# A change to a kernel

A Trainium2 kernel in raw Bass. Each change is traced through the code before it is run; then its result is given, and at the end why.

## The inputs

From the reference program:

~~~python
kernel_name = 'mk_decoder_preln_d1_seqx_r4_5d173c'
~~~

The reference program's inputs, by name, type and shape:

~~~text
x: float32 [8, 512, 256]
ctx_1024: float32 [8, 64, 256]
L0_attn_Wqa: float32 [256, 64]
L0_attn_Wqb: float32 [64, 256]
L0_attn_Wkva: float32 [256, 32]
L0_attn_Wkvb: float32 [32, 128]
L0_attn_Wout: float32 [256, 256]
L0_attn_bout: float32 [256]
L0_xattn_wq: float32 [256, 1024]
L0_xattn_wk: float32 [256, 1024]
L0_xattn_wv: float32 [256, 1024]
L0_xattn_wo: float32 [1024, 256]
L0_xattn_bo: float32 [256]
L0_xattn_w1: float32 [256, 1024]
L0_xattn_b1: float32 [1024]
L0_xattn_w2: float32 [1024, 256]
L0_xattn_b2: float32 [256]
L0_xattn_ln1_g: float32 [256]
L0_xattn_ln1_b: float32 [256]
L0_xattn_ln2_g: float32 [256]
L0_xattn_ln2_b: float32 [256]
L0_ffn_W1: float32 [1024, 256]
L0_ffn_b1: float32 [1024]
L0_ffn_W2: float32 [256, 1024]
L0_ffn_b2: float32 [256]
~~~

## The kernel

This version passes the check below. Parts that the changes do not touch are left out, as marked.

~~~python
from collections import namedtuple
from contextlib import ExitStack
import numpy as np
import concourse.bass as bass
from concourse import mybir
F32 = mybir.dt.float32
F32R = mybir.dt.float32r
BF16 = mybir.dt.bfloat16
ALU = mybir.AluOpType
ACT = mybir.ActivationFunctionType
AX_X = mybir.AxisListType.X
P = 128
B = 8
S = 512
TT = S // P
E = 256
C = E // P
H = 16
KVH = 4
G = H // KVH
D = E // H
# ... lines 22 to 24 left out
XH = 16
XD = 64
XI = XH * XD
XT = XI // P
# ... lines 29 to 34 left out
PAIRS = [(0, 0), (0, 1), (0, 2), (1, 0), (1, 1), (2, 0)]
PARTS = 3
SROWS = len(PAIRS) * D
MROWS = 3
SPLIT = 512
# ... lines 40 to 53 left out
    sums = np.zeros((XT, P, 32), np.float32)
# ... lines 55 to 65 left out
def project_programs(nc, sems, a, scr):
    with ExitStack() as ctx:
        def sb(name, shape, dt):
            return ctx.enter_context(nc.sbuf_tensor("p1_" + name, shape, dt))
# ... lines 70 to 76 stand in the diff
        NOUT = 3 * 16
        KW = KVH * D
        ident = sb("ident", [P, P], F32)
# ... lines 80 to 88 left out
        eps = sb("eps", [P, TT], F32)
        minus_half = sb("minus_half", [P, TT], F32)
        x = sb("x", [P, 2, TT, E], F32)
        stats = sb("stats", [P, 2, TT, 6], F32)
        mv = sb("mv", [P, 2, TT, 2], F32)
        var = sb("var", [P, 2, TT], F32)
        rstd = sb("rstd", [P, 2, TT], F32)
# ... lines 96 to 112 left out
        zeroed = sem("zeroed")
# ... lines 114 to 118 left out
        pool_step = sem("pool_step")
# ... lines 120 to 140 left out
        released = sem("released")
# ... lines 142 to 291 left out
        def gpsimd(pool, behind):
            def rsqrt(k):
                pool.wait_ge(stats_ready, 1)
                pool.sem_inc(stats_ready, -1)
                nc.gpsimd.tensor_tensor(var[:, k], mv[:, k, :, 1], eps[:, :], ALU.add).then_inc(pool_step, 1)
                pool.wait_ge(pool_step, 1)
                pool.sem_inc(pool_step, -1)
                nc.gpsimd.tensor_tensor(rstd[:, k], var[:, k], minus_half[:, :], ALU.pow).then_inc(rstd_ready, 1)
            def pair(ahead):
                for step in range(RING):
                    rows = P if step % UNITS < 2 else KW
                    pool.wait_ge(turned, 1)
                    pool.sem_inc(turned, -1)
                    nc.gpsimd.tensor_tensor(rot[0:rows, step], xc[0:rows, step], xs[0:rows, step], ALU.add).then_inc(rot_ready, 1)
                    if ahead and step < 2:
                        rsqrt(step)
            for k in range(2):
                rsqrt(k)
            with pool.Fori(0, B // 2 - 1):
                pair(True)
            pair(False)
# ... lines 313 to 439 left out
            pe.sem_inc(XR_free, -2)
# ... lines 441 to 471 stand in the diff
        loaded = sem("loaded")
        minus_set = sem("minus_set")
        consts_pe = sem("consts_pe")
        q_in = [[sem(f"q_in{k}_{g}") for g in range(KVH)] for k in range(2)]
        kv_in = [[sem(f"kv_in{k}_{z}") for z in range(2)] for k in range(2)]
        A_ready = sem("A_ready")
        A_free = sem("A_free")
        dve_step = sem("dve_step")
        maxima_done = sem("maxima_done")
        pool_step = sem("pool_step")
# ... lines 482 to 497 left out
        AUNITS = [(3, 0, 1), (2, 0, 1), (3, 1, 1), (2, 1, 1), (1, 0, 2), (3, 2, 1), (2, 2, 1), (3, 3, 1), (2, 3, 1),
                  (1, 2, 2), (0, 0, 4)]
        AB = 4
# ... lines 501 to 503 left out
        def place(s, turn=True):
            return s + 1 if turn and s >= TURN else s
# ... lines 506 to 530 stand in the diff
                sp.sem_inc(o_ready, -1)
                sp.dma_start(scr["o"][b, g], o[:, g % 2, :]).then_inc(o_out[g % 2], 16)
            def turn_over(done, o_group, fresh):
# ... lines 534 to 537 left out
                        load_keys(sp, b, k, g // 2)
# ... lines 539 to 545 stand in the diff
                    elif has_next:
                        maxima(1 - k, 0)
                    if g >= 1:
                        turn_over(b, g - 1, (b + 2, k, g - 1) if more else None)
                    elif not first:
# ... lines 551 to 556 stand in the diff
                else:
# ... lines 558 to 563 left out
            batch(1, 1, False, True, True)
            with sp.Fori(1, B // 2 - 1) as it:
# ... lines 566 to 580 stand in the diff
                nc.vector.tensor_copy(ident_b[:, :], ident[:, :])
                nc.vector.tensor_copy(mask_b[:, :], mask[:, S - P:S]).then_inc(consts_pe, 1)
            def maxima(g):
                for u, (i, r0, n) in enumerate(AUNITS):
                    bank, w, h = psA[(len(AUNITS) * g + u) % AB], P * (i + 1), g * G + r0
                    dve.wait_ge(A_ready, 1)
                    dve.sem_inc(A_ready, -1)
                    if n == 1:
                        nc.vector.tensor_tensor_reduce(out=bank[:, 0:w], in0=bank[:, 0:w], in1=mask[:, S - w:S], scale=1.0,
                                                       scalar=MASKED, op0=ALU.add, op1=ALU.max,
                                                       accum_out=mx[:, h, i:i + 1]).then_inc(A_free, 1)
                    else:
                        nc.vector.tensor_reduce(mx[:, h:h + n, i], bank[:, 0:n * w].rearrange("p (r k) -> p r k", r=n), AX_X,
                                                ALU.max).then_inc(A_free, 1)
            front({"constants": constants, "masks": masks})
            with dve.Fori(0, B):
# ... lines 597 to 605 stand in the diff
                                        ).then_inc(masked, 1)
            def split(g):
# ... lines 608 to 611 left out
                nc.gpsimd.tensor_copy(hi, rows).then_inc(pool_step, 1)
                pool.wait_ge(pool_step, 1)
                pool.sem_inc(pool_step, -1)
# ... lines 615 to 617 left out
                nc.gpsimd.tensor_copy(mid, mrem[:, :]).then_inc(pool_step, 1)
                pool.wait_ge(pool_step, 1)
                pool.sem_inc(pool_step, -1)
                nc.gpsimd.tensor_tensor(low, mrem[:, :], mid, ALU.subtract).then_inc(split_ready, 1)
            front({})
            weight, pieces = weight_splitter(nc, pool, stage, *split_sems, splits)
            done = [0]
            def weights(n):
                for _i in range(n):
# ... lines 627 to 633 stand in the diff
                        if j == TT - 1 and (g + AHEAD < KVH or has_next):
# ... lines 635 to 640 stand in the diff
            weights(EARLY)
            split(1)
            weights(EARLY)
            for b in range(SPLIT_BATCHES):
# ... lines 645 to 652 stand in the diff
                load_values(act, 1, 1, z)
            for i in range(2):
                act.sem_inc(o_out[i], 16)
            def out(g):
                act.wait_ge(O_ready, 1)
                act.sem_inc(O_ready, -1)
                act.wait_ge(o_out[g % 2], 16)
                act.sem_inc(o_out[g % 2], -16)
                nc.scalar.activation(o[:, g % 2, :], psO[:, :], ACT.Copy).then_inc(o_ready, 1)
            def maxima(bank, g):
                act.wait_ge(S_ready, 1)
                act.sem_inc(S_ready, -1)
                nc.scalar.activation(mrows[:, g, :], bank[0:MROWS * NG, 0:P], ACT.Copy).then_inc(exp_done, 1)
                act.drain().then_inc(m_ready, 1)
            def batch(first, has_next):
                for g in range(KVH):
                    turn = g + 1 < KVH or has_next
                    for s, (j, r0, n) in enumerate(SUNITS):
                        if turn and s == TURN:
                            maxima(psS[TURN % SB], (g + 1) % KVH)
                        w = widths[j]
# ... lines 674 to 680 stand in the diff
                        if s == OUT_AT and (g >= 1 or not first):
                            out((g - 1) % KVH)
            maxima(psS[0], 0)
            act.wait_ge(released, 1)
            act.sem_inc(released, -1)
            batch(True, True)
# ... lines 687 to 694 stand in the diff
                    pe.wait_ge(kv_in[k][g // 2], 16 * (len(PAIRS) + 1))
# ... lines 696 to 700 left out
                bank = psA[(len(AUNITS) * g + unit) % AB]
# ... lines 702 to 709 stand in the diff
            def maxima(bank, g):
                pe.wait_ge(split_ready, 1)
                pe.sem_inc(split_ready, -1)
                nc.tensor.matmul(bank[0:MROWS * NG, 0:P], msplit[:, g].rearrange("p i x -> p (i x)"), ident_b[:, :],
                                 start=True, stop=True).then_inc(S_ready, 1)
# ... lines 715 to 724 stand in the diff
                pe.wait_ge(masked, 1)
                pe.sem_inc(masked, -1)
# ... lines 727 to 734 stand in the diff
            def batch(k, first, has_next):
                used = [0 if first else WAITED - KVH * RING]
# ... lines 737 to 776 left out
            pe.wait_ge(minus_set, 1)
            pe.sem_inc(minus_set, -1)
            batch(0, True, True)
            batch(1, False, True)
            with pe.Fori(1, B // 2 - 1):
                batch(0, False, True)
# ... lines 783 to 811 stand in the diff
            units += [(S_, 1)] if t == 0 else []
            units += [(K_, t + 1, 0)] if follows else []
# ... lines 814 to 818 left out
            units += [(V_, t + 1, 0)] if follows else []
# ... lines 820 to 852 stand in the diff
        psKV = [ps(f"psKV{i}", [P, S]) for i in range(KV_BANKS)]
        psMN = [ps(f"psMN{i}", [P, S]) for i in range(MN_BANKS)]
        pools = {}
        bank = {}
# ... lines 857 to 861 left out
        const_in = sem("const_in")
        small_in = sem("small_in")
        cols_ready = sem("cols_ready")
        cols_done = sem("cols_done")
        cx_in = sem("cx_in")
        stage_in = [sem(f"stage_in{i}") for i in range(2)]
        stage_free = [sem(f"stage_free{i}") for i in range(2)]
        wo_in = sem("wo_in")
# ... lines 870 to 872 left out
        zeroed = sem("zeroed")
        pool_step = sem("pool_step")
        var_ready = sem("var_ready")
        rs_ready = sem("rs_ready")
        cn_ready = sem("cn_ready")
# ... lines 878 to 885 left out
        KV_free = sem("KV_free")
        MN_free = sem("MN_free")
# ... lines 888 to 901 left out
        n_out = [sem(f"n_out{z}") for z in range(BT)]
# ... lines 903 to 916 stand in the diff
                    if (t, z) == (NTILE - 3, BT - 1):
# ... lines 918 to 931 left out
                if t == 0:
                    sp.wait_ge(rden_ready, 1)
                    sp.sem_inc(rden_ready, -1)
                    sp.dma_start(scr["rden"].rearrange("b h t -> (b h) t"), sums[:, :]).then_inc(rden_out, 16)
                    behind["sums"]()
# ... lines 937 to 978 stand in the diff
# ... lines 979 to 983 left out
                    nc.scalar.activation(k2[:, cols], tile[:, :], ACT.Square).then_inc(KV_free, 1)
                    if i == 1:
                        act.drain().then_inc(k_ready, 1)
                elif u[0] == V_:
                    _, t, i = u
# ... lines 989 to 1011 left out
                elif u[0] == N_:
                    _, t, z, i = u
# ... lines 1014 to 1021 left out
                    nc.scalar.activation(nh[:, z, 2 * i:2 * i + 2, :].rearrange("p t n -> p (t n)"), tile[:, :],
# ... lines 1023 to 1029 stand in the diff
                dve.sem_inc(step, -1)
            def heads(x):
# ... lines 1032 to 1044 left out
            def ternary(tile, i, cc, nn):
# ... lines 1046 to 1048 left out
                nc.vector.engine_nop().then_inc(MN_free, 1)
                nc.vector.tensor_scalar(nthr[:, :], thr[:, :], -0.5, None, ALU.mult)
                stepped(nc.vector.tensor_scalar(half[:, :], thr[:, :], 0.5, None, ALU.mult))
                stepped(nc.vector.tensor_scalar(tern, stage[i], nthr[:, 0:1], None, ALU.is_lt))
# ... lines 1053 to 1071 stand in the diff
                last = nc.vector.tensor_scalar(cx[:, t, :], cx[:, t, :], mv[:, t, 0:1], rstd[:, t:t + 1], ALU.subtract, ALU.mult)
            last.then_inc(cn_ready, 1)
            for u in units:
# ... lines 1075 to 1080 left out
                                            ).then_inc(cn_parts, 1)
# ... lines 1082 to 1087 stand in the diff
                    if i == 0 and q == 0:
# ... lines 1089 to 1091 left out
                        nc.vector.tensor_tensor(wol[:, :, :], wo[:, :, :], woh[:, :, :].bitcast(F32), ALU.subtract).then_inc(wo_parts, 1)
                    dve.wait_ge(ternT_ready, 1)
                    dve.sem_inc(ternT_ready, -1)
                    if i == 0:
                        dst, src = w["t1"][:, :, 2 * q * P:(2 * q + 2) * P], tile[:, :].rearrange("p (c n) -> p c n", c=C)
                    else:
                        dst, src = w["t2"][:, 2 * q:2 * q + 2, :], tile[:, :].rearrange("p (t n) -> p t n", t=2)
# ... lines 1099 to 1110 left out
                elif u[0] == N_:
# ... lines 1112 to 1124 left out
                    if t == 0 and (z, i) == (1, 3):
                        dve.wait_ge(sums_in, 16)
                        dve.sem_inc(sums_in, -16)
# ... lines 1128 to 1155 stand in the diff
                        pe.sem_inc(cn_parts, -C)
# ... lines 1157 to 1213 left out
                if u in behind:
                    if u == (M_, NTILE - 1, 0, 1):
                        pe.wait_ge(KV_free, KV_BANKS)
                        pe.sem_inc(KV_free, -KV_BANKS)
                    behind[u]()
            pe.wait_ge(MN_free, MN_BANKS)
            pe.sem_inc(MN_free, -MN_BANKS)
# ... lines 1221 to 1232 stand in the diff
        Stage = namedtuple("Stage", "name kind first pair")
# ... lines 1234 to 1240 left out
        S_PAIR, A_PAIR = 0, 1
# ... lines 1242 to 1280 stand in the diff
        sums = psY[2 * S_PAIR]
        const_in = sem("const_in")
# ... lines 1283 to 1295 left out
        pool_step = sem("pool_step")
# ... lines 1297 to 1968 left out
                def close():
                    stage, m = held.pop(0)
                    finish(stage, m)
                    if stage is MLP and m == 0:
                        attention_rows()
                    transposes(finished, (stage.name, m))
# ... lines 1975 to 2005 left out
def decoder_block(nc, a, out):
    def dram(name, shape, dt=F32):
        return nc.dram_tensor(name, shape, dt).ap()
    scr = {"q": dram("q_parts", [3, D, B, H, S], BF16), "k": dram("k_parts", [3, B, D, KVH, S], BF16),
# ... lines 2010 to 2058 stand in the diff
    w = {name: (sb(name + "_hi", [P, k, n], F32R), sb(name + "_lo", [P, k, n], F32R))
# ... lines 2060 to 2063 left out
    vectors = (("bout", "L0_attn_bout", C), ("ln1_g", "L0_xattn_ln1_g", C), ("ln1_b", "L0_xattn_ln1_b", C),
# ... lines 2065 to 2067 left out
    w["all_columns"] = sb("columns", [P, w["ncols"]], F32)
    w["vectors"] = []
    at = 0
# ... lines 2071 to 2078 left out
def split_list(a, w, cw):
    some = SPLIT // P
    selectors = [(a["selectors"][t:t + some].rearrange("t p m -> p t m"), w["spread_sel"][:, t:t + some, :], None)
                 for t in range(0, XT, some)]
    def piece(at, n):
        return slice(at, min(at + SPLIT, n))
    return selectors + [(a[source][c * P:(c + 1) * P, piece(at, hi.shape[2])], hi[:, c, piece(at, hi.shape[2])], lo[:, c, piece(at, hi.shape[2])])
            for source, (hi, lo) in (("L0_xattn_wk", cw["wk"]), ("L0_xattn_wv", cw["wv"]),
                                     ("L0_attn_Wout", w["wout"]), ("L0_xattn_w1", w["w1"]), ("L0_xattn_w2", w["w2"]),
                                     ("L0_xattn_wq", w["wq"]))
            for c in range(hi.shape[1]) for at in range(0, hi.shape[2], SPLIT)]
def weight_splitter(nc, pool, stage, stage_in, hi_done, lo_done, splits):
    def staged(i):
        shape = splits[i][0].shape
# ... lines 2093 to 2098 left out
        _, hi, lo = splits[i]
# ... lines 2100 to 2137 left out
~~~

## The check

Each version is built for the chip and then run in the instruction-level simulator with its race detector on. The run must end, and the outputs must be finite and agree with the reference within bounds. A version can fail by a data race, a semaphore race, a deadlock, NaN or inf, wrong values, a read of memory that it has not written, or a refusal by the build. The simulator fills memory that was never written with NaN and refuses most reads of bytes that still belong to an earlier tile.

## Change 1, to the kernel above

~~~diff
--- before.py
+++ after.py
@@ -70,7 +70,7 @@
         def ps(name, shape):
             return ctx.enter_context(nc.psum_tensor("p1_" + name, shape, F32))
         def sem(name):
-            return sems.enter_context(nc.semaphore("p1_" + name))
+            return sems.new("p1_" + name)
         UNITS = 3
         RING = 2 * UNITS
         T0_AT = 3
@@ -441,31 +441,35 @@
         return Programs(sync, gpsimd, scalar, vector, tensor), released
 def attend_programs(nc, sems, a, scr, splits, split_sems, released):
     with ExitStack() as ctx:
-        def sb(name, shape, dt):
-            return ctx.enter_context(nc.sbuf_tensor("p2_" + name, shape, dt))
+        def sb(name, shape, dt, side="left"):
+            return ctx.enter_context(nc.sbuf_tensor("p2_" + name, shape, dt, side=side))
         def ps(name, shape):
             return ctx.enter_context(nc.psum_tensor("p2_" + name, shape, F32))
         def sem(name):
-            return sems.enter_context(nc.semaphore("p2_" + name))
+            return sems.new("p2_" + name)
         AHEAD = 2
         NG = G * TT
         widths = [S - P * j for j in range(TT)]
         starts = [G * sum(widths[:j]) for j in range(TT)]
-        probs = sb("probs", [P, 2, G * sum(widths)], F32)
-        o = sb("o", [P, 2, S], F32)
+        stage = [sb(f"stage{i}", [P, SPLIT], F32, "right") for i in range(2)]
+        qs_0 = sb("qs0", [P, H, S], BF16, "right")
+        ks_0 = sb("ks0", [P, KVH, S], BF16, "right")
+        v_0 = sb("v0", [P, KVH, TT, 2 * D], F32, "right")
+        probs_0 = sb("probs0", [P, G * sum(widths)], F32)
+        qs = [qs_0, sb("qs1", [P, H, S], BF16)]
+        ks = [ks_0, sb("ks1", [P, KVH, S], BF16)]
+        v = [v_0, sb("v1", [P, KVH, TT, 2 * D], F32)]
         ident = sb("ident", [P, P], F32)
         ident_b = sb("ident_b", [P, P], BF16)
         SB = 3
         mask = sb("mask", [P, S], F32)
         mask_b = sb("mask_b", [P, P], BF16)
-        qs = sb("qs", [P, 2, H, S], BF16)
-        ks = sb("ks", [P, 2, KVH, S], BF16)
-        v = sb("v", [P, 2, KVH, TT, 2 * D], F32)
         mx = sb("mx", [P, H, TT], F32)
         mrem = sb("mrem", [P, NG], F32)
         msplit = sb("msplit", [P, KVH, MROWS, NG], BF16)
         mrows = sb("mrows", [MROWS * NG, KVH, P], BF16)
-        stage = [sb(f"stage{i}", [P, SPLIT], F32) for i in range(2)]
+        probs = [probs_0, sb("probs1", [P, G * sum(widths)], F32)]
+        o = sb("o", [P, 2, S], F32)
         psA = [ps(f"psA{i}", [P, S]) for i in range(4)]
         psS = [ps(f"psS{i}", [P, S]) for i in range(SB)]
         psO = ps("psO", [P, S])
@@ -506,25 +510,25 @@
         def load_keys(queue, b, k, z):
             two = slice(z * KVH // 2, (z + 1) * KVH // 2)
             for row, (_, pk) in enumerate(PAIRS):
-                queue.dma_start(ks[row * D:(row + 1) * D, k, two].rearrange("p g t -> p (g t)"),
+                queue.dma_start(ks[k][row * D:(row + 1) * D, two].rearrange("p g t -> p (g t)"),
                                 scr["k"][pk, b, :, two].rearrange("d g t -> d (g t)")).then_inc(kv_in[k][z], 16)
         def load_values(queue, b, k, z):
             two = slice(z * KVH // 2, (z + 1) * KVH // 2)
-            queue.dma_start(v[:, k, two].rearrange("p g t n -> p (g t n)"),
+            queue.dma_start(v[k][:, two].rearrange("p g t n -> p (g t n)"),
                             scr["v"][b].rearrange("p (z n) -> p z n", z=2)[:, z]).then_inc(kv_in[k][z], 16)
-        def sync(sp, front):
+        def sync(sp, behind, front):
             def constants():
                 for dst, src in ((ident[:, :], a["ident"]), (mask[:, S - P:S], a["mask"])):
                     sp.dma_start(dst, src).then_inc(loaded, 16)
             def load_queries(b, k, g):
                 heads = slice(g * G, (g + 1) * G)
                 for row, (pq, _) in enumerate(PAIRS):
-                    sp.dma_start(qs[row * D:(row + 1) * D, k, heads, :].rearrange("p h t -> p (h t)"),
+                    sp.dma_start(qs[k][row * D:(row + 1) * D, heads, :].rearrange("p h t -> p (h t)"),
                                  scr["q"][pq, :, b, heads, :].rearrange("d h t -> d (h t)")).then_inc(q_in[k][g], 16)
             def maxima(k, g):
                 sp.wait_ge(m_ready, 1)
                 sp.sem_inc(m_ready, -1)
-                sp.dma_start(qs[SROWS:SROWS + MROWS, k, g * G:(g + 1) * G, :].rearrange("i h t -> i (h t)"), mrows[:, g, :]
+                sp.dma_start(qs[k][SROWS:SROWS + MROWS, g * G:(g + 1) * G, :].rearrange("i h t -> i (h t)"), mrows[:, g, :]
                              ).then_inc(m_in[g], 16)
             def store(b, g):
                 sp.wait_ge(o_ready, 1)
@@ -539,7 +543,7 @@
                 store(done, o_group)
                 if fresh is not None and g % 2 == 1:
                     load_values(sp, b, k, g // 2)
-            def batch(b, k, first, more, has_next):
+            def batch(b, k, first, more, has_next, behind={}):
                 for g in range(KVH):
                     if g + 1 < KVH:
                         maxima(k, g + 1)
@@ -551,6 +555,8 @@
                         turn_over(b - 1, KVH - 1, (b + 1, 1 - k, KVH - 1) if has_next else None)
                     if first and g + 1 < KVH:
                         load_queries(1, 1, g + 1)
+                    if g in behind:
+                        behind[g]()
             def first_batch(n):
                 if n < KVH:
                     load_queries(0, 0, n)
@@ -566,15 +572,17 @@
                 for k in range(2):
                     batch(2 * it + k, k, False, True, True)
             batch(B - 2, 0, False, False, True)
-            batch(B - 1, 1, False, False, False)
+            batch(B - 1, 1, False, False, False, behind)
             store(B - 1, KVH - 1)
             for i in range(2):
                 sp.wait_ge(o_out[i], 16)
                 sp.sem_inc(o_out[i], -16)
-        def vector(dve, front):
+        def vector(dve, behind, front):
             def constants():
                 nc.vector.memset(mask[:, 0:S - P], 0.0)
-                nc.vector.memset(ks[SROWS:P, :, :, :], -1.0).then_inc(minus_set, 1)
+                for k in range(2):
+                    last = nc.vector.memset(ks[k][SROWS:P, :, :], -1.0)
+                last.then_inc(minus_set, 1)
             def masks():
                 dve.wait_ge(loaded, 2 * 16)
                 dve.sem_inc(loaded, -(2 * 16))
@@ -597,9 +605,9 @@
                 for g in range(KVH):
                     maxima(g)
                     nc.vector.engine_nop().then_inc(maxima_done, 1)
-        def gpsimd(pool, front):
+        def gpsimd(pool, behind, front):
             def causal(g, j):
-                square = probs[:, g % 2, starts[j]:starts[j] + G * widths[j]].rearrange("p (r q) -> p r q", r=G)[:, :, 0:P]
+                square = probs[g % 2][:, starts[j]:starts[j] + G * widths[j]].rearrange("p (r q) -> p r q", r=G)[:, :, 0:P]
                 pool.wait_ge(tile_done, 1)
                 pool.sem_inc(tile_done, -1)
                 nc.gpsimd.affine_select(square, square, [[0, G], [1, P]], ALU.is_ge, 0.0, base=0, channel_multiplier=-1
@@ -627,7 +635,7 @@
                     if done[0] < pieces:
                         weight(done[0])
                         done[0] += 1
-            def batch(has_next, some):
+            def batch(has_next, some, behind={}):
                 for g in range(KVH):
                     for j in range(TT):
                         causal(g, j)
@@ -635,6 +643,8 @@
                             split((g + AHEAD) % KVH)
                         if j in (0, TT - 1):
                             weights(some)
+                        if (g, j) in behind:
+                            behind[g, j]()
             split(0)
             pool.wait_ge(released, 1)
             pool.sem_inc(released, -1)
@@ -645,8 +655,8 @@
                 batch(True, 1)
             with pool.Fori(SPLIT_BATCHES, B - 1):
                 batch(True, 0)
-            batch(False, 0)
-        def scalar(act, front):
+            batch(False, 0, behind)
+        def scalar(act, behind, front):
             front({})
             for z in range(2):
                 load_keys(act, 1, 1, z)
@@ -674,7 +684,7 @@
                         at = starts[j] + r0 * w
                         act.wait_ge(S_ready, 1)
                         act.sem_inc(S_ready, -1)
-                        nc.scalar.activation(probs[:, g % 2, at:at + n * w], psS[place(s, turn) % SB][:, 0:n * w], ACT.Exp,
+                        nc.scalar.activation(probs[g % 2][:, at:at + n * w], psS[place(s, turn) % SB][:, 0:n * w], ACT.Exp,
                                              scale=SCALE).then_inc(exp_done, 1)
                         if s in LAST:
                             act.drain().then_inc(tile_done, 1)
@@ -687,8 +697,9 @@
             with act.Fori(1, B - 1):
                 batch(False, True)
             batch(False, False)
+            behind()
             out(KVH - 1)
-        def tensor(pe, front):
+        def tensor(pe, behind, front):
             def score_rows(k, g, unit):
                 i, r0, n = AUNITS[unit]
                 if unit == 0 and g % 2 == 0:
@@ -702,8 +713,8 @@
                 pe.wait_ge(A_free, 1)
                 pe.sem_inc(A_free, -1)
                 for z in range(n):
-                    last = nc.tensor.matmul(bank[:, z * w:(z + 1) * w], qs[0:SROWS, k, g * G + r0 + z, i * P:(i + 1) * P],
-                                            ks[0:SROWS, k, g, 0:w], start=True, stop=(n == 1))
+                    last = nc.tensor.matmul(bank[:, z * w:(z + 1) * w], qs[k][0:SROWS, g * G + r0 + z, i * P:(i + 1) * P],
+                                            ks[k][0:SROWS, g, 0:w], start=True, stop=(n == 1))
                     if n > 1:
                         last = nc.tensor.matmul(bank[:, z * w + i * P:(z + 1) * w], ident_b[:, :], mask_b[:, :], start=False, stop=True)
                 last.then_inc(A_ready, 1)
@@ -715,10 +726,10 @@
             def score_cols(bank, k, g, s):
                 j, r0, n = SUNITS[s]
                 w = widths[j]
-                key = ks[0:SROWS + MROWS, k, g, j * P:(j + 1) * P]
+                key = ks[k][0:SROWS + MROWS, g, j * P:(j + 1) * P]
                 for z in range(n):
                     h = g * G + r0 + z
-                    last = nc.tensor.matmul(bank[:, z * w:(z + 1) * w], key, qs[0:SROWS + MROWS, k, h, j * P:S],
+                    last = nc.tensor.matmul(bank[:, z * w:(z + 1) * w], key, qs[k][0:SROWS + MROWS, h, j * P:S],
                                             start=True, stop=True)
                 last.then_inc(S_ready, 1)
             def values(k, g, j):
@@ -727,8 +738,8 @@
                 w = widths[j]
                 for r in range(G):
                     at = starts[j] + r * w
-                    last = nc.tensor.matmul(psO[32 * r:32 * r + 32, j * P:S], v[:, k, g, j, :],
-                                            probs[:, g % 2, at:at + w], start=(j == 0), stop=(j == TT - 1))
+                    last = nc.tensor.matmul(psO[32 * r:32 * r + 32, j * P:S], v[k][:, g, j, :],
+                                            probs[g % 2][:, at:at + w], start=(j == 0), stop=(j == TT - 1))
                 if j == TT - 1:
                     last.then_inc(O_ready, 1)
             WAITED = KVH * RING - SB
@@ -783,29 +794,30 @@
                 batch(1, False, True)
             batch(0, False, True)
             left = batch(1, False, False)
+            pe.wait_ge(A_free, 4)
+            pe.sem_inc(A_free, -4)
+            behind()
             pe.wait_ge(exp_done, left)
             pe.sem_inc(exp_done, -left)
             for j in range(TT):
                 values(1, KVH - 1, j)
-            pe.wait_ge(A_free, 4)
-            pe.sem_inc(A_free, -4)
         return Programs(sync, gpsimd, scalar, vector, tensor)
 def prepare_programs(nc, sems, a, scr, w, cw):
     with ExitStack() as ctx:
-        def sb(name, shape, dt):
-            return ctx.enter_context(nc.sbuf_tensor("p3_" + name, shape, dt))
+        def sb(name, shape, dt, side="left"):
+            return ctx.enter_context(nc.sbuf_tensor("p3_" + name, shape, dt, side=side))
         def ps(name, shape):
             return ctx.enter_context(nc.psum_tensor("p3_" + name, shape, F32))
         def sem(name):
-            return sems.enter_context(nc.semaphore("p3_" + name))
+            return sems.again("p3_" + name)
         BT = P // CTX
         NTILE = B // BT
         WN = 2048
         KV_BANKS, MN_BANKS = 3, 5
         KINDS = "CKVSTMN"
         C_, K_, V_, S_, T_, M_, N_ = KINDS
-        units = [(C_, c) for c in range(C)] + [(S_, 0)]
-        units += [(K_, 0, 0), (K_, 0, 1), (V_, 0, 0), (V_, 0, 1)] + [(T_, 0, q) for q in range(4)]
+        ahead = [(C_, c) for c in range(C)]
+        units = ahead + [(K_, 0, 0), (K_, 0, 1), (S_, 0), (V_, 0, 0), (V_, 0, 1)] + [(T_, 0, q) for q in range(4)]
         for t in range(NTILE):
             follows = t + 1 < NTILE
             units += [(M_, t, 0, 0), (M_, t, 0, 1)]
@@ -820,33 +832,33 @@
             units += [(N_, t, 1, 0), (N_, t, 1, 1)]
             units += [(V_, t + 1, 1)] if follows else []
             units += [(N_, t, 1, 2), (N_, t, 1, 3)]
-        cx = sb("cx", [P, NTILE, E], F32)
-        wo = sb("wo", [P, XT, E], F32)
-        cnh, cnl = sb("cnh", [P, C, NTILE * P], F32R), sb("cnl", [P, C, NTILE * P], F32R)
-        ident = sb("ident", [P, P], F32)
-        ones = sb("ones", [P, P], F32)
+        cx = sb("cx", [P, NTILE, E], F32, "right")
+        wo = sb("wo", [P, XT, E], F32, "right")
+        cnh, cnl = sb("cnh", [P, C, NTILE * P], F32R, "right"), sb("cnl", [P, C, NTILE * P], F32R, "right")
+        ident = sb("ident", [P, P], F32, "right")
+        ones = sb("ones", [P, P], F32, "right")
+        vecs = sb("vecs", [w["ncols"], P], F32, "right")
+        k2 = sb("k2", [P, XI], F32, "right")
+        cnT = k2[:, :].rearrange("p (c n) -> p c n", c=C)
+        eps = sb("eps", [P, NTILE], F32, "right")
+        mhalf = sb("mhalf", [P, XH], F32, "right")
+        stats = sb("stats", [P, NTILE, 6], F32, "right")
+        mv = sb("mv", [P, NTILE, 2], F32, "right")
+        var = sb("var", [P, NTILE], F32, "right")
+        rstd = sb("rstd", [P, NTILE], F32, "right")
+        nh = sb("nh", [P, BT, XT, E], F32R)
+        nl = sb("nl", [P, BT, XT, E], F32R)
+        sums = sb("sums", [B * H, S], F32)
         abs_sum = sb("abs_sum", [P, 2], F32)
         thr = sb("thr", [P, 1], F32)
         half = sb("half", [P, 1], F32)
         nthr = sb("nthr", [P, 1], F32)
-        vecs = sb("vecs", [w["ncols"], P], F32)
-        sums = sb("sums", [B * H, S], F32)
-        eps = sb("eps", [P, NTILE], F32)
-        mhalf = sb("mhalf", [P, XH], F32)
-        stats = sb("stats", [P, NTILE, 6], F32)
-        mv = sb("mv", [P, NTILE, 2], F32)
-        var = sb("var", [P, NTILE], F32)
-        rstd = sb("rstd", [P, NTILE], F32)
         k = sb("k", [P, 2, XI], F32)
         v = sb("v", [P, 2, XI], F32)
-        k2 = sb("k2", [P, XI], F32)
-        cnT = k2[:, :].rearrange("p (c n) -> p c n", c=C)
         n2 = sb("n2", [P, XH], F32)
         rn = sb("rn", [P, XH], F32)
         woh, wol = sb("woh", [P, XT, E], F32R), sb("wol", [P, XT, E], F32R)
         bdh, bdl = sb("bdh", [P, XT, P], F32R), sb("bdl", [P, XT, P], F32R)
-        nh = sb("nh", [P, BT, XT, E], F32R)
-        nl = sb("nl", [P, BT, XT, E], F32R)
         stage = [nh[:, i].bitcast(F32).rearrange("p t n -> p (t n)") for i in range(2)]
         absw = nl[:, 0].bitcast(F32).rearrange("p t n -> p (t n)")
         tern = nl[:, 1].bitcast(F32).rearrange("p t n -> p (t n)")
@@ -903,14 +915,21 @@
         rden_ready = sem("rden_ready")
         rden_out = sem("rden_out")
         context_free = sem("context_free")
+        o_stored = sem("o_stored")
         terns = [(a["L0_ffn_W1"].rearrange("(c p) n -> p c n", p=P), FT, E),
                  (a["L0_ffn_W2"].rearrange("(c p) n -> p c n", p=P), C, FT * P)]
-        def sync(sp, behind):
-            sp.dma_start(cx[:, :, :], a["ctx_1024"].rearrange("(t b) s f -> (b s) t f", b=BT)).then_inc(cx_in, 16)
-            for i, (src, cc, _) in enumerate(terns):
-                sp.dma_start(stage[i].rearrange("p (c n) -> p c n", c=cc), src).then_inc(stage_in[i], 16)
-                if i == 0:
-                    sp.dma_start(wo[:, :, :], a["L0_xattn_wo"].rearrange("(c p) n -> p c n", p=P)).then_inc(wo_in, 16)
+        def sync(sp, behind, front):
+            def context():
+                sp.dma_start(cx[:, :, :], a["ctx_1024"].rearrange("(t b) s f -> (b s) t f", b=BT)).then_inc(cx_in, 16)
+                sp.dma_start(ident[:, :], a["ident"]).then_inc(const_in, 16)
+                for name, at, n in w["vectors"]:
+                    sp.dma_start(vecs[at:at + n, :], a[name].rearrange("(c p) -> c p", p=P)).then_inc(small_in, 16)
+                sp.dma_start(wo[:, :, :], a["L0_xattn_wo"].rearrange("(c p) n -> p c n", p=P)).then_inc(wo_in, 16)
+            def ternary_weights():
+                for i, (src, cc, _) in enumerate(terns):
+                    sp.dma_start(stage[i].rearrange("p (c n) -> p c n", c=cc), src).then_inc(stage_in[i], 16)
+            front({0: context, KVH - 1: ternary_weights})
+            sp.sem_inc(o_stored, 1)
             sp.dma_start(sums[:, :], scr["o"].rearrange("b g (r x) t -> (b g r) x t", r=G)[:, D, :]).then_inc(sums_in, 16)
             for t in range(NTILE):
                 for z in range(BT):
@@ -937,42 +956,43 @@
             for z in range(BT):
                 sp.wait_ge(n_out[z], 32)
                 sp.sem_inc(n_out[z], -32)
-        def gpsimd(pool, behind):
-            pool.wait_ge(var_ready, 1)
-            pool.sem_inc(var_ready, -1)
-            nc.gpsimd.tensor_tensor(var[:, :], mv[:, :, 1], eps[:, :], ALU.add).then_inc(pool_step, 1)
-            pool.wait_ge(pool_step, 1)
-            pool.sem_inc(pool_step, -1)
-            nc.gpsimd.tensor_tensor(rstd[:, :], var[:, :], mhalf[:, 0:NTILE], ALU.pow).then_inc(rs_ready, 1)
+        def gpsimd(pool, behind, front):
+            def context():
+                pool.wait_ge(var_ready, 1)
+                pool.sem_inc(var_ready, -1)
+                nc.gpsimd.tensor_tensor(var[:, :], mv[:, :, 1], eps[:, :], ALU.add).then_inc(pool_step, 1)
+                pool.wait_ge(pool_step, 1)
+                pool.sem_inc(pool_step, -1)
+                nc.gpsimd.tensor_tensor(rstd[:, :], var[:, :], mhalf[:, 0:NTILE], ALU.pow).then_inc(rs_ready, 1)
+            front({(2, 0): context})
             with pool.Fori(0, NTILE):
                 pool.wait_ge(n2_ready, 1)
                 pool.sem_inc(n2_ready, -1)
                 nc.gpsimd.tensor_tensor(rn[:, :], n2[:, :], mhalf[:, :], ALU.pow).then_inc(rn_ready, 1)
-        def scalar(act, behind):
-            act.dma_start(ident[:, :], a["ident"]).then_inc(const_in, 16)
-            for name, at, n in w["vectors"]:
-                act.dma_start(vecs[at:at + n, :], a[name].rearrange("(c p) -> c p", p=P)).then_inc(small_in, 16)
+        def scalar(act, behind, front):
             def absolute(i):
                 act.wait_ge(stage_in[i], 16)
                 act.sem_inc(stage_in[i], -16)
                 nc.scalar.activation(absw, stage[i], ACT.Abs, accum_out=abs_sum[:, i:i + 1]).then_inc(sum_pe, 1)
-            absolute(0)
-            act.wait_ge(cols_ready, 1)
-            act.sem_inc(cols_ready, -1)
-            nc.scalar.activation(w["all_columns"][:, :], psMN[MN_BANKS - 1][:, 0:w["ncols"]], ACT.Copy).then_inc(cols_done, 1)
-            act.wait_ge(cols_done, 1)
-            act.sem_inc(cols_done, -1)
-            for u in units:
-                tile = bank[u][0]
-                if u[0] == C_:
-                    c = u[1]
+            def context():
+                act.wait_ge(cols_ready, 1)
+                act.sem_inc(cols_ready, -1)
+                nc.scalar.activation(w["all_columns"][:, :], psKV[KV_BANKS - 1][:, 0:w["ncols"]], ACT.Copy).then_inc(cols_done, 1)
+                act.wait_ge(cols_done, 1)
+                act.sem_inc(cols_done, -1)
+                for u in ahead:
+                    tile, c = bank[u][0], u[1]
                     act.wait_ge(C_ready, 1)
                     act.sem_inc(C_ready, -1)
                     nc.scalar.activation(cnh[:, c, :], tile[:, :], ACT.Identity, bias=w["ln1_b"][:, c:c + 1], scale=w["ln1_g"][:, c:c + 1])
                     nc.scalar.activation(cnT[:, c, :], tile[:, :], ACT.Identity, bias=w["ln1_b"][:, c:c + 1],
                                          scale=w["ln1_g"][:, c:c + 1]).then_inc(cnT_done, 1)
                     act.drain().then_inc(KV_free, 1)
-                elif u[0] == K_:
+            front(context)
+            absolute(0)
+            for u in units[len(ahead):]:
+                tile = bank[u][0]
+                if u[0] == K_:
                     _, t, i = u
                     cols = slice(i * S, (i + 1) * S)
                     act.wait_ge(KV_ready, 1)
@@ -1023,7 +1043,7 @@
                                          ACT.Copy).then_inc(nh_ready, 1)
                 if u in behind:
                     behind[u]()
-        def vector(dve, behind):
+        def vector(dve, behind, front):
             def stepped(instruction):
                 instruction.then_inc(step, 1)
                 dve.wait_ge(step, 1)
@@ -1053,19 +1073,18 @@
                 nc.vector.scalar_tensor_tensor(out=tern, in0=stage[i], scalar=half[:, 0:1], in1=tern,
                                                op0=ALU.is_gt, op1=ALU.subtract).then_inc(tern_ready, 1)
                 nc.vector.engine_nop().then_inc(stage_free[i], 1)
+            front()
+            dve.wait_ge(cx_in, 16)
+            dve.sem_inc(cx_in, -16)
             nc.vector.memset(ones[:, :], 1.0).then_inc(ones_set, 1)
             nc.vector.memset(eps[:, :], EPS)
             nc.vector.memset(mhalf[:, :], -0.5)
-            dve.wait_ge(cx_in, 16)
-            dve.sem_inc(cx_in, -16)
             for t in range(NTILE):
                 last = nc.vector.bn_stats(stats[:, t], cx[:, t, :])
             stepped(last)
             for t in range(NTILE):
                 last = nc.vector.bn_aggr(mv[:, t, :], stats[:, t])
             last.then_inc(var_ready, 1)
-            nc.vector.memset(bdh[:, :, :].bitcast(F32), 0.0)
-            nc.vector.memset(bdl[:, :, :].bitcast(F32), 0.0).then_inc(zeroed, 1)
             dve.wait_ge(rs_ready, 1)
             dve.sem_inc(rs_ready, -1)
             for t in range(NTILE):
@@ -1082,6 +1101,10 @@
                 elif u[0] == S_:
                     ternary(tile, u[1], *terns[u[1]][1:])
                     if u[1] == 0:
+                        dve.wait_ge(o_stored, 1)
+                        dve.sem_inc(o_stored, -1)
+                        nc.vector.memset(bdh[:, :, :].bitcast(F32), 0.0)
+                        nc.vector.memset(bdl[:, :, :].bitcast(F32), 0.0).then_inc(zeroed, 1)
                         key_norms(0)
                 elif u[0] == T_:
                     _, i, q = u
@@ -1128,28 +1151,29 @@
                         nc.vector.reciprocal(sums[:, :], sums[:, :]).then_inc(rden_ready, 1)
                 if u in behind:
                     behind[u]()
-        def tensor(pe, behind):
-            pe.wait_ge(const_in, 16)
-            pe.sem_inc(const_in, -16)
-            pe.wait_ge(small_in, 16 * len(w["vectors"]))
-            pe.sem_inc(small_in, -(16 * len(w["vectors"])))
-            nc.tensor.transpose(psMN[MN_BANKS - 1][:, 0:w["ncols"]], vecs[0:w["ncols"], :], ident[0:w["ncols"], 0:w["ncols"]]
-                                ).then_inc(cols_ready, 1)
-            for u in units:
-                tile, wait = bank[u]
-                if wait:
-                    free = KV_free if u[0] in (C_, K_, V_) else MN_free
-                    pe.wait_ge(free, 1)
-                    pe.sem_inc(free, -1)
-                if u[0] == C_:
-                    c = u[1]
-                    if c == 0:
-                        pe.wait_ge(cn_ready, 1)
-                        pe.sem_inc(cn_ready, -1)
+        def tensor(pe, behind, front):
+            def context():
+                pe.wait_ge(const_in, 16)
+                pe.sem_inc(const_in, -16)
+                pe.wait_ge(small_in, 16 * len(w["vectors"]))
+                pe.sem_inc(small_in, -(16 * len(w["vectors"])))
+                nc.tensor.transpose(psKV[KV_BANKS - 1][:, 0:w["ncols"]], vecs[0:w["ncols"], :], ident[0:w["ncols"], 0:w["ncols"]]
+                                    ).then_inc(cols_ready, 1)
+                pe.wait_ge(cn_ready, 1)
+                pe.sem_inc(cn_ready, -1)
+                for u in ahead:
+                    tile, c = bank[u][0], u[1]
                     for t in range(NTILE):
                         last = nc.tensor.transpose(tile[:, t * P:(t + 1) * P], cx[:, t, c * P:(c + 1) * P], ident[:, :])
                     last.then_inc(C_ready, 1)
-                elif u[0] in (K_, V_):
+            front(context)
+            for u in units[len(ahead):]:
+                tile, wait = bank[u]
+                if wait:
+                    free = KV_free if u[0] in (K_, V_) else MN_free
+                    pe.wait_ge(free, 1)
+                    pe.sem_inc(free, -1)
+                if u[0] in (K_, V_):
                     kind, t, i = u
                     if u == (K_, 0, 0):
                         pe.wait_ge(cn_parts, C)
@@ -1221,12 +1245,12 @@
         return Programs(sync, gpsimd, scalar, vector, tensor)
 def mix_programs(nc, sems, a, scr, w, out):
     with ExitStack() as ctx:
-        def sb(name, shape, dt):
-            return ctx.enter_context(nc.sbuf_tensor("p4_" + name, shape, dt))
+        def sb(name, shape, dt, side="left"):
+            return ctx.enter_context(nc.sbuf_tensor("p4_" + name, shape, dt, side=side))
         def ps(name, shape):
             return ctx.enter_context(nc.psum_tensor("p4_" + name, shape, F32))
         def sem(name):
-            return sems.enter_context(nc.semaphore("p4_" + name))
+            return sems.again("p4_" + name)
         LAG = 3
         SQ = 4
         Q, M, X, T = "query", "mlp", "cross", "ternary"
@@ -1242,39 +1266,40 @@
         TB = P // 32
         def place(stage, m):
             return (stage.first + m) % LAG
-        def four_rows(name):
-            return sb(name, [P, TT, E], F32)
+        def four_rows(name, side="left"):
+            return sb(name, [P, TT, E], F32, side)
+        oh = sb("oh", [P, C, S], F32R, "right")
+        o = sb("o", [P, C, S], F32, "right")
+        ol = sb("ol", [P, C, S], F32R, "right")
+        ident = sb("ident", [P, P], F32, "right")
+        select = sb("select", [P, XT, 32], F32, "right")
+        n2 = sb("n2", [P, P], F32, "right")
+        rh, rs = sb("rh", [P, P], F32R, "right"), sb("rs", [P, S], F32R, "right")
+        eps = sb("eps", [P, TT], F32, "right")
+        mhalf = sb("mhalf", [P, TT], F32, "right")
+        signs = sb("signs", [P, 4], F32, "right")
+        minus = signs[:, 0:1]
+        stats = sb("stats", [P, TT, 6], F32, "right")
+        mv1, mv2, mv3 = (sb(f"mv{i}", [P, TT, 2], F32, "right") for i in (1, 2, 3))
+        var1, var2, var3 = (sb(f"var{i}", [P, TT], F32, "right") for i in (1, 2, 3))
+        rstd1, rstd2, rstd3 = (sb(f"rstd{i}", [P, TT], F32, "right") for i in (1, 2, 3))
+        both1 = sb("both1", [P, TT], F32, "right")
+        x1b = four_rows("x1b", "right")
+        hl = sb("hl", [P, LAG, S], F32R, "right")
         xin = four_rows("xin")
         biases = sb("biases", [P, 4, E], F32)
         x1, z = four_rows("x1"), four_rows("z")
         feat = sb("feat", [P, C, S], F32)
         fh, fl = sb("fh", [P, C, S], F32R), sb("fl", [P, C, S], F32R)
         q0 = four_rows("q0")
-        oh = sb("oh", [P, C, S], F32R)
-        o = sb("o", [P, C, S], F32)
-        ol = sb("ol", [P, C, S], F32R)
-        ident = sb("ident", [P, P], F32)
-        eps = sb("eps", [P, TT], F32)
-        mhalf = sb("mhalf", [P, TT], F32)
-        select = sb("select", [P, XT, 32], F32)
-        signs = sb("signs", [P, 4], F32)
-        minus = signs[:, 0:1]
-        stats = sb("stats", [P, TT, 6], F32)
-        mv1, mv2, mv3 = (sb(f"mv{i}", [P, TT, 2], F32) for i in (1, 2, 3))
-        var1, var2, var3 = (sb(f"var{i}", [P, TT], F32) for i in (1, 2, 3))
-        rstd1, rstd2, rstd3 = (sb(f"rstd{i}", [P, TT], F32) for i in (1, 2, 3))
-        both1 = sb("both1", [P, TT], F32)
-        n2 = sb("n2", [P, P], F32)
-        rh, rs = sb("rh", [P, P], F32R), sb("rs", [P, S], F32R)
-        x1b, base = four_rows("x1b"), four_rows("base")
+        bh, bl = sb("bh", [P, C, S], F32R), sb("bl", [P, C, S], F32R)
+        th, tl = sb("th", [P, C, S], F32R), sb("tl", [P, C, S], F32R)
+        nw = [sb(f"n{i}", [P, XT, E], F32R) for i in range(2)]
+        base, x2 = four_rows("base"), four_rows("x2")
         q = sb("q", [P, XT, S], F32)
         sq = sb("sq", [P, SQ, S], F32)
         h = sb("h", [P, LAG, S], F32)
-        hh, hl = sb("hh", [P, LAG, S], F32R), sb("hl", [P, LAG, S], F32R)
-        x2 = four_rows("x2")
-        bh, bl = sb("bh", [P, C, S], F32R), sb("bl", [P, C, S], F32R)
-        th, tl = sb("th", [P, C, S], F32R), sb("tl", [P, C, S], F32R)
-        nw = [sb(f"n{i}", [P, XT, E], F32R) for i in range(2)]
+        hh = sb("hh", [P, LAG, S], F32R)
         psY_2, psY_3, psT = ps("psY2", [P, S]), ps("psY3", [P, S]), ps("psT", [P, S])
         psG = [ps(f"psG{i}", [P, S]) for i in range(LAG)]
         psY = [ps("psY0", [P, S]), ps("psY1", [P, S]), psY_2, psY_3]
@@ -2010,49 +2035,70 @@
            "v": dram("v_ones", [B, P, KVH * TT * 2 * D]), "o": dram("o_sums", [B, KVH, P, S]),
            "rden": dram("rden", [B, H, S]), "n": dram("n_parts", [B, 2, P, XT * E])}
     with ExitStack() as ctx:
-        signals = ctx.enter_context(ExitStack())
-        project, released = project_programs(nc, signals, a, scr)
+        sems = Semaphores(nc, ctx)
+        project, released = project_programs(nc, sems, a, scr)
         w = mixing_weights(nc, ctx)
         stage_in = [ctx.enter_context(nc.semaphore(f"split_stage_in{i}")) for i in range(2)]
         split_sems = (stage_in, *(ctx.enter_context(nc.semaphore(f"split_{part}_done")) for part in ("hi", "lo")))
         with ExitStack() as until_n:
             cw = context_weights(nc, until_n)
-            attend = attend_programs(nc, signals, a, scr, split_list(a, w, cw), split_sems, released)
-            with nc.Block() as block:
-                @block.sync
-                def _(sp):
-                    attend.sync(sp, lambda behind: project.sync(sp, behind))
-                @block.gpsimd
-                def _(pool):
-                    attend.gpsimd(pool, lambda behind: project.gpsimd(pool, behind))
-                @block.scalar
-                def _(act):
-                    attend.scalar(act, lambda behind: project.scalar(act, behind))
-                @block.vector
-                def _(dve):
-                    attend.vector(dve, lambda behind: project.vector(dve, behind))
-                @block.tensor
-                def _(pe):
-                    attend.tensor(pe, lambda behind: project.tensor(pe, behind))
-            signals.close()
-            prepare = prepare_programs(nc, ctx, a, scr, w, cw)
-        mix = mix_programs(nc, ctx, a, scr, w, out)
+            attend = attend_programs(nc, sems, a, scr, split_list(a, w, cw), split_sems, released)
+            prepare = prepare_programs(nc, sems, a, scr, w, cw)
+        mix = mix_programs(nc, sems, a, scr, w, out)
         with nc.Block() as block:
             @block.sync
             def _(sp):
-                mix.sync(sp, lambda behind: prepare.sync(sp, behind))
+                def first(behind):
+                    project.sync(sp, behind)
+                def second(behind):
+                    attend.sync(sp, behind, first)
+                def third(behind):
+                    prepare.sync(sp, behind, second)
+                mix.sync(sp, third)
             @block.gpsimd
             def _(pool):
-                mix.gpsimd(pool, lambda behind: prepare.gpsimd(pool, behind))
+                def first(behind):
+                    project.gpsimd(pool, behind)
+                def second(behind):
+                    attend.gpsimd(pool, behind, first)
+                def third(behind):
+                    prepare.gpsimd(pool, behind, second)
+                mix.gpsimd(pool, third)
             @block.scalar
             def _(act):
-                mix.scalar(act, lambda behind: prepare.scalar(act, behind))
+                def first(behind):
+                    project.scalar(act, behind)
+                def second(behind):
+                    attend.scalar(act, behind, first)
+                def third(behind):
+                    prepare.scalar(act, behind, second)
+                mix.scalar(act, third)
             @block.vector
             def _(dve):
-                mix.vector(dve, lambda behind: prepare.vector(dve, behind))
+                def first(behind):
+                    project.vector(dve, behind)
+                def second():
+                    attend.vector(dve, {}, first)
+                def third(behind):
+                    prepare.vector(dve, behind, second)
+                mix.vector(dve, third)
             @block.tensor
             def _(pe):
-                mix.tensor(pe, lambda behind: prepare.tensor(pe, behind))
+                def first(behind):
+                    project.tensor(pe, behind)
+                def second(behind):
+                    attend.tensor(pe, behind, first)
+                def third(behind):
+                    prepare.tensor(pe, behind, second)
+                mix.tensor(pe, third)
+class Semaphores:
+    def __init__(self, nc, ctx):
+        self.nc, self.ctx, self.done = nc, ctx, []
+    def new(self, name):
+        self.done.append(self.ctx.enter_context(self.nc.semaphore(name)))
+        return self.done[-1]
+    def again(self, name):
+        return self.done.pop(0) if self.done else self.ctx.enter_context(self.nc.semaphore(name))
 def mixing_weights(nc, ctx):
     def sb(name, shape, dt):
         return ctx.enter_context(nc.sbuf_tensor("w_" + name, shape, dt))
~~~

### Trace

Step 1. Hunks in order.
- `sem` in project: `sems.new`. Attend the same. Prepare and mix: `sems.again`, which pops project's and then attend's semaphores.
- Attend buffers: `qs`, `ks`, `v`, `probs` become two-element lists. `stage`, `qs0`, `ks0`, `v0` go to side "right"; the rest are reordered on the left.
- Indexing follows the lists; the `ks` memset is split per k.
- `behind` hooks in the last attend batch: sync at g = 0 and 3, pool at (2,0), act before `out(KVH - 1)`, PE before the last `values`.
- PE's wait for 4 `A_free` moves ahead of the hook.
- Prepare: buffers reordered, context part split off, columns go to `psKV[2]` instead of `psMN[4]`, (S_,0) moves behind two K_ units, new `o_stored`, and the `bdh`/`bdl` memset is delayed.
- Mix: buffers reordered.
- One Block replaces two; four programs nest.

Step 2. Space and addresses. Bytes per partition, attend right, counted from the top: stage 0-4096, qs0 -20480, ks0 -24576, v0 -26624. Left, counted above the weights: probs0 0-20480, qs1 -36864, ks1 -40960, v1 -43008, small ones to 47808, probs1 -68288, o -72384. Taking BT = 2 and NTILE = 4, prepare right is cx 0-4096, wo -12288, cnh/cnl -20480, ident, ones, vecs -22016, k2 -26112, small ones to about 26400. Prepare left is nh -16384, nl -32768, sums -34816, scalars, k to about 43130, v to about 51330, woh, wol to about 67840, bdh, bdl to about 76030. The tensors and their sizes are those of before, so each program's total does not grow by moving some of them to the other end.

Step 3. Does sync's g = 0 hook overwrite live batch-6 data? In `batch(B-1, 1, ...)` at g = 0, `turn_over(b - 1, KVH - 1, ...)` runs before `behind[0]()`, and it stores group (6,3) after `sp.wait_ge(o_ready, 1)`. That signal follows act's `out`, which waits `O_ready` from the last `values` of batch 6. PE completes matmuls in order, so every read of qs0, ks0 and v0 is over; batch 7 has k = 1. So wo, ident and vecs land on dead bytes.

cx lands on the two split stages. Pool's splits run in the early batches, and pool's later `causal` leads through `masked` and PE to this store. There are 2+4+4+2+4+8+4 = 28 pieces at eight a batch with `some` = 1, plus EARLY. SPLIT_BATCHES is in left-out lines; the final batches pass `some` = 0, so the splits are done by then.

Step 4. Does the g = 3 hook overwrite probs0? `turn_over(b, g - 1, None)` stores (7,2) first, hence PE has finished group 2, the last user of `probs[0]`. Group 3 uses `probs[1]`. The two ternary loads fill 0-16384, inside probs0's 20480. No live reader remains.

Step 5. Can the hooks form a cycle? DVE leaves attend after the maxima of (7,3). Pool's `split(3)` at g = 1, j = 3 already needs those maxima, so at (2,0) DVE depends on nothing later from pool. DVE then needs only `cx_in`, given at sync's g = 0, and raises `var_ready`. Pool answers `rs_ready`; DVE raises `cn_ready`.

PE arrives after all its scores and `A_free` 4, transposes the columns and raises `cols_ready`. Act arrives after its last exponential, copies, and takes `C_ready` twice. Then PE does `values` of group 3, whose `masked` comes from pool past its hook; act does `out(3)`, sync stores. No step waits backwards.

Step 6. PSUM. psKV0-2 fall on psA0-2, psMN0-4 on psA3, psS0-2, psO, by allocation order. All psA reads are over: four returned `A_free` credits account for the four banks. Columns sit in psKV2, C_ units in psKV0 and psKV1; the lines building `bank` are left out, but by unit order (K_,0,0) gets psKV2. Act has waited `cols_done` before raising `cnT_done`, DVE's `cn_parts` follows from that, and PE waits `cn_parts` C before (K_,0,0). The column read precedes the overwrite.

Is psO free when an MN unit writes it? The first MN unit is now (S_,0), which needs act's `absolute(0)`, after act's `out(3)`. K_ units before it use only psKV. This explains moving the columns, and closes the bank question.

Step 7. Prepare's left writes. `absolute(0)` writes absw at 16384-24576, over probs0's tail and qs1, after `out(3)`, thus after every matmul of attend. k over qs1/ks1/v1 and v over the masks, mrows and probs1 are written later still. DVE's thr and tern depend on the sum from S_, again after `out(3)`. sums at 32768 is loaded by sync after its final `o_out` waits, which also order all stores to `scr["o"]` before that read.

bdh at 67840 meets o at 64K and up, which the store DMA still reads. DVE waits `o_stored`, raised by sync only after both `o_out` waits. woh and wol stay under probs1 and are split later, in V_ and T_. DVE's early memsets of ones, eps and mhalf are on the right, behind `cx_in`; that wait too puts them after v0 and ks0.

Step 8. Do recycled semaphores overlap live ones? The first prepare names, const_in through cn_ready and C_ready, come from project's list, whose users ended long before batch 7. Its last member in attend, `released`, is consumed by pool and act at attend's start. Should prepare need more names than project made, the next are `loaded`, `minus_set`, `consts_pe`, consumed early, then `q_in`. `o_stored` is created last and raised after attend has drained through sync. Project's count and left-over values lie in left-out lines; the printed pairs (wait then `sem_inc` by the same amount) end at zero. The suspicion finds no support but is not fully countable.

Step 9. Project against attend. `constants` still runs inside project, and now writes ks1 at 36864 and ident at 43008 above the weights, where ident was at 45056. Project's total size is in left-out lines; visible parts (x 8192, ident, rings of six) do not suggest reaching weights (w and cw, over 100 KB) plus 36 KB. Not decidable in full.

Step 10. Mix. Its first left tensors through q0 total 32768, the size of cw, as before. oh, o, ol still fall on cx and wo; x1b on cnl, ident, ones; bh to tl on nh; nw on nl. hl ends near 27.6 KB on the right and so covers k2 and dead small buffers. base and q cover sums, k, v, woh; the lines writing them are mostly left out. PE's in-order completion puts query results after prepare's matmuls unless hooked earlier.

Step 11. Names. `attend.vector(dve, {}, first)` matches its three parameters; `front()` in prepare's vector calls `second()` with none. The memset on partitions 96-127 stays legal. `key_norms(0)` still follows K_ on PE.

Step 12. No printed line yields a fault. The riskiest access is the context load over qs0, ks0 and the stages, closed by `sp.wait_ge(o_ready, 1)` in the store of (6,3). The bdh memset over o is closed by `dve.wait_ge(o_stored, 1)`. Remaining doubt is semaphore recycling and hidden mix overlaps; a data race would be the likeliest failure. The forecast is a pass.

Verdict before the run: it passes the check (chance of passing: 73 in 100).

### Result

The version passed the check. It also gave the right result on a Trainium2 chip.

## Why change 1 passed

A near version failed with a data race:

~~~text
RaceCondition: Single-core race (core 0)
WRITE(p3_bdh) without proper synchronization with prior op READ(p2_o) that updates None to 16, but this WRITE only waited on None >= 0 since its last clear or decrement (256 increments before that are not counted). The prior op is SDMA packets on HWDGE queue of SP (qSPDynamicHW) engines 0,1,2,3,4,5,6,7,8,9,10,11,12,13,14,15 (#465 on engine 0).
Prior Instruction I-898 :  SP DMACopy out=[dt.float32@o_sums_set+2031616:[[512, 128], [1, 512]]] in=[dt.float32@p2_o_set+512:[[1024, 128], [1, 512]]] queue=qSPDynamicHW mode=Copy oob_is_err=True cce_op=AluOpType.bypass single_packet=False ant_dge_precooked=True  update:S[p2_o_out1]+=16
[cut]
~~~

From that version to this one:

~~~diff
--- before.py
+++ after.py
@@ -916,4 +916,5 @@
         rden_out = sem("rden_out")
         context_free = sem("context_free")
+        o_stored = sem("o_stored")
         terns = [(a["L0_ffn_W1"].rearrange("(c p) n -> p c n", p=P), FT, E),
                  (a["L0_ffn_W2"].rearrange("(c p) n -> p c n", p=P), C, FT * P)]
@@ -929,4 +930,5 @@
                     sp.dma_start(stage[i].rearrange("p (c n) -> p c n", c=cc), src).then_inc(stage_in[i], 16)
             front({0: context, KVH - 1: ternary_weights})
+            sp.sem_inc(o_stored, 1)
             sp.dma_start(sums[:, :], scr["o"].rearrange("b g (r x) t -> (b g r) x t", r=G)[:, D, :]).then_inc(sums_in, 16)
             for t in range(NTILE):
@@ -1100,4 +1102,6 @@
                     ternary(tile, u[1], *terns[u[1]][1:])
                     if u[1] == 0:
+                        dve.wait_ge(o_stored, 1)
+                        dve.sem_inc(o_stored, -1)
                         nc.vector.memset(bdh[:, :, :].bitcast(F32), 0.0)
                         nc.vector.memset(bdl[:, :, :].bitcast(F32), 0.0).then_inc(zeroed, 1)
~~~

The easiest break is DVE's zeroing of `bdh`. Recounted above the weights, `bdh` occupies about 67840 to 71936 bytes per partition and attend's `o` 68288 to 72384. The nested single `Block` lets prepare's DVE reach that memset while attend's last output store may still be reading `o`.

The near version shows this. Its prior operation I-898 reads `p2_o_set+512`, the second half of `o` (70336 to 72384), and writes `o_sums_set+2031616`. That offset is 31 × 65536, batch 7 group 3. The pair is named: this read and WRITE(p3_bdh).

The chain through act's `out(KVH - 1)`, `absolute(0)` and the (S_, 0) unit, whose wait on PE is in left-out lines, would order DVE after `o` was filled, but not after the DMA finished reading it. The lines that differ supply that order. Sync waits `o_out[i]` for 16 on both halves, then does `sp.sem_inc(o_stored, 1)`. DVE does `dve.wait_ge(o_stored, 1)` before the memset.

The rule that a DMA is done only at its full count of 16 is the Trainium skill's, on its DMA page. Before the change, attend and prepare stood in separate `Block`s, with attend's sync ending on those `o_out` waits.

The trace in hindsight. The forecast was right. Step 7 decided it: it met the `bdh` over `o` overlap and closed it with `o_stored`, the exact pair in the near version's message. Step 7 is false in "o at 64K and up": step 2's sums put `o` at 68288, where 64K is 65536. Step 3's 28 pieces, step 6's bank for (K_, 0, 0) and the S_ wait, step 8's semaphore count and step 9's "over 100 KB" of weights rested on left-out lines or guesses. Step 9 also lists only `ks1`, though the early memset writes `ks0` on the right as well. The pass settles the recycling, project and mix overlap doubts for the simulator. The reported chip run gave the right result.

To carry over. When two programs that stood in separate blocks are nested into one, check each early write of the later program against DMA reads of the earlier one's output buffers. For a compute write such as this memset, require a wait that follows the DMA's full completion count, not merely the instruction that filled the buffer.
